# A change to a kernel

A Trainium2 kernel in Tile for eight cores. Each change is traced through the code before it is run; then its result is given, and at the end why.

## The inputs

From the reference program:

~~~python
kernel_name = 'mk_adaln_d1_jaxref_r4_f7cf9a'
~~~

The reference program's inputs, by name, type and shape, before any split over the cores:

~~~text
L0_attn_x: bfloat16 [4, 1024, 512]
L0_attn_ln1_g: bfloat16 [512]
L0_attn_ln1_b: bfloat16 [512]
L0_attn_ln2_g: bfloat16 [512]
L0_attn_ln2_b: bfloat16 [512]
L0_attn_tm_w: bfloat16 [512]
L0_attn_tm_u: bfloat16 [512]
L0_attn_tm_mu_r: bfloat16 [512]
L0_attn_tm_mu_k: bfloat16 [512]
L0_attn_tm_mu_v: bfloat16 [512]
L0_attn_tm_Wr: bfloat16 [512, 512]
L0_attn_tm_Wk: bfloat16 [512, 512]
L0_attn_tm_Wv: bfloat16 [512, 512]
L0_attn_tm_Wout: bfloat16 [512, 512]
L0_attn_cm_mu_r: bfloat16 [512]
L0_attn_cm_mu_k: bfloat16 [512]
L0_attn_cm_Wr: bfloat16 [512, 512]
L0_attn_cm_Wk: bfloat16 [512, 512]
L0_attn_cm_Wv: bfloat16 [512, 512]
L0_ffn_Wr: bfloat16 [8, 512]
L0_ffn_Wg: bfloat16 [8, 352, 512]
L0_ffn_Wu: bfloat16 [8, 352, 512]
L0_ffn_Wd: bfloat16 [8, 512, 352]
L0_ffn_Wsg: bfloat16 [704, 512]
L0_ffn_Wsu: bfloat16 [704, 512]
L0_ffn_Wsd: bfloat16 [512, 704]
L0_c: bfloat16 [4, 512]
L0_wmod: bfloat16 [512, 3072]
~~~

## The kernel

This version passes the check below. Parts that the changes do not touch are left out, as marked.

~~~python
import concourse.bass as bass
import concourse.tile as tile
from concourse import mybir
from concourse.libnrt import PhysicalAddress
from concourse.replica_groups import get_dma_mask_from_physical, logical_to_physical_core_id
BF = mybir.dt.bfloat16
F16 = mybir.dt.float16
F32 = mybir.dt.float32
I32 = mybir.dt.int32
U16 = mybir.dt.uint16
ALU = mybir.AluOpType
ACTF = mybir.ActivationFunctionType
# ... lines 13 to 16 left out
EPS = 1e-5
GROUPS = [list(range(8))]
R = 126
# ... lines 20 to 31 left out
def kernel(tc, ins, outs):
    nc = tc.nc
    out = outs[0]
    A = lambda n: ins["L0_attn_" + n]
    Fw = lambda n: ins["L0_ffn_" + n]
    V, S, G, PE, SP = nc.vector, nc.scalar, nc.gpsimd, nc.tensor, nc.sync
    import contextlib
    es = contextlib.ExitStack()
    with es:
        pool = lambda n, b=1: es.enter_context(tc.sbuf_pool(name=n, bufs=b))
        cp, wp, ap_, kp = pool("const"), pool("wts"), pool("act"), pool("work", 2)
        ps = es.enter_context(tc.psum_pool(name="ps", bufs=3))
        pt_cm = tc.psum_pool(name="pt", bufs=1)
        pt = pt_cm.__enter__()
        ep_cm = tc.sbuf_pool(name="early", bufs=1)
        ep = ep_cm.__enter__()
        mm = lambda: ps.tile([128, 512], F32, tag="mm", name="mm")
        ma = lambda: pt.tile([128, 512], F32, tag="ma", name="ma", bufs=2)
        tp = lambda: pt.tile([128, 1024], BF, tag="tp", name="tp", bufs=3)
        big = lambda i: ap_.tile([128, 4112], BF, tag=f"big{i}", name=f"big{i}")
        nat1 = ep.tile([128, 7, 256], BF, name="nat1")
        for i in range(3):
            S.dma_start(out=nat1[:, i, :], in_=A(TW[i])[:, :])
        wm = big(1)[:, 0:4096].rearrange("p (k n) -> p k n", k=4)
# ... lines 56 to 65 stand in the diff
        xin = A("x")
# ... lines 67 to 96 stand in the diff
        G.memset(ident[:], 0.0)
        G.affine_select(out=ident[:], in_=ident[:], compare_op=ALU.not_equal, fill=1.0, base=0,
# ... lines 99 to 105 stand in the diff
        G.memset(onesm[:], 1.0 / 512)
        mtab = cp.tile([128, 8, 5], F32, name="mtab")
        G.memset(mtab[:], 0.0)
        G.memset(mtab[:, 1:8:2, 0:1], 1.0)
        for b in range(4):
            G.memset(mtab[:, 2 * b:2 * b + 2, 1 + b:2 + b], 1.0)
# ... lines 112 to 117 stand in the diff
        G.memset(tri[:], 1.0)
        G.affine_select(out=tri[:], in_=tri[:], compare_op=ALU.is_gt, fill=0.0, base=0,
                        pattern=[[1, 128]], channel_multiplier=-1)
        io = lambda t, pat, **kw: G.iota(t, pat, allow_small_or_imprecise_dtypes=True, **kw)
        iota8 = cp.tile([128, 8], F32, name="iota8")
        io(iota8[:], [[1, 8]], base=0, channel_multiplier=0)
        base128 = cp.tile([128, 8], F32, name="base128")
        io(base128[:].rearrange("p (a b) -> p a b", a=4), [[256, 4], [R, 2]], base=0, channel_multiplier=0)
        it16 = cp.tile([128, 8, 16], BF, name="it16")
        io(it16[:], [[0, 8], [1, 16]], base=0, channel_multiplier=0)
        it64 = cp.tile([128, 64], BF, name="it64")
        io(it64[:], [[1, 64]], base=0, channel_multiplier=0)
        val4 = cp.tile([128, 2], F32, name="val4")
        io(val4[:], [[512, 2]], base=0, channel_multiplier=4)
        pidx = cp.tile([128, 1], I32, name="pidx")
        io(pidx[:], [[0, 1]], base=0, channel_multiplier=1)
        plo = cp.tile([128, 2], I32, name="plo")
        V.tensor_scalar(plo[:, 0:1], pidx[:], 15, None, ALU.bitwise_and)
        V.tensor_scalar(plo[:, 1:2], pidx[:], 4, None, ALU.arith_shift_right)
        plof = cp.tile([128, 2], F32, name="plof")
        V.tensor_copy(plof[:], plo[:])
        Qm = cp.tile([128, 128], F16, name="Qm")
        V.tensor_scalar(Qm[:], it16[:].rearrange("p a b -> p (a b)"), plof[:, 0:1], None, ALU.is_equal)
# ... lines 141 to 153 stand in the diff
                for j in range(2):
                    PE.transpose(p[:, (i * 2 + j) * 128:(i * 2 + j + 1) * 128], nat1[:, i, j * 128:(j + 1) * 128], ident[:])
            S.copy(src1[:].rearrange("p a b -> p (a b)"), p[:, 0:768])
        def src_2():
            p = tp()
# ... lines 159 to 170 stand in the diff
                for a in range(4):
                    PE.transpose(p[:, i * 352 + a * 88:i * 352 + (a + 1) * 88], natg[0:88, i, a, :], ident[0:88, 0:88])
            S.copy(src3[:, 0:704], p[:, 0:704])
            p = tp()
            for f, (f0, fn) in enumerate(FT):
# ... lines 176 to 181 stand in the diff
                    p = tp()
                    for kk in range(2):
                        k = k2_ * 2 + kk
# ... lines 185 to 203 stand in the diff
        for k in range(4):
            PE.transpose(pv[:, 2 * k:2 * k + 1], cown[:, k * 128:(k + 1) * 128], ident[0:1, 0:1])
        V.tensor_copy(ccol[:, :, 4], pv[:, 0:8:2])
        def c_all():
            pv = tp()
            for k in range(4):
                PE.transpose(pv[:, 4 * k:4 * k + 4], call[:, k * 128:(k + 1) * 128], ident[0:4, 0:4])
            V.tensor_copy(ccol[:, :, 0:4], pv[:, 0:16].rearrange("p (k v) -> p k v", k=4))
            S.activation(sg[:, :, 0:4], ccol[:, :, 0:4], ACTF.Sigmoid)
            V.tensor_mul(sc[:, :, 0:4], sg[:, :, 0:4], ccol[:, :, 0:4])
# ... lines 214 to 226 stand in the diff
            if name in vecA:
                i = vecA.index(name)
                return vcA[:, k, i:i + 1]
            i = vecB.index(name)
            return vcB[:, k, i:i + 1]
        ub = cp.tile([128, 4], F32, name="ub")
        def lhs1(w, ct, dt):
            o = w * 256 + (ct % 2) * 128
            return dst1[:, dt * 2 + ct // 2, o:o + 128]
        def lhs2(w, ct, dt):
            o = w * 256 + (ct % 2) * 128
            return dst2[:, dt * 2 + ct // 2, o:o + 128]
        def row2(w, ct):
# ... lines 240 to 252 stand in the diff
        S.activation(sg[:, :, 4], ccol[:, :, 4], ACTF.Sigmoid)
        sc = cp.tile([128, 4, 5], BF, name="sc")
        V.tensor_mul(sc[:, :, 4], sg[:, :, 4], ccol[:, :, 4])
        scb = cp.tile([128, 4, 128], BF, name="scb")
        V.tensor_copy(scb[:], sc[:, :, 4:5].to_broadcast([128, 4, 128]))
        def mod_row(src):
            p = mm()
# ... lines 260 to 308 stand in the diff
        h_sb = ap_.tile([128, 4, 512], BF, tag="h_sb", name="h_sb")
        hT = ap_.tile([128, 4, 514], BF, tag="hT", name="hT")
        xa = ap_.tile([128, 2052], BF, tag="xa", name="xa")[:, 0:2048].rearrange("p (t d) -> p t d", t=4)
        h2T = ap_.tile([128, 2052], BF, tag="h2T", name="h2T")[:].rearrange("p (k n) -> p k n", k=4)
        hraw = cp.tile([128, 4, 2], F32, name="hraw")
# ... lines 314 to 361 stand in the diff
            if g == 0:
                p = mm()
                for dt in range(4):
                    for ct in range(4):
# ... lines 366 to 385 stand in the diff
                S.activation(h2T[:, k, 1 + g * 256:257 + g * 256], pz[:, k * 256:(k + 1) * 256],
                             ACTF.Identity, bias=vc("ln2_b", k), scale=vc("ln2_g", k))
        ga = cp.tile([128, 512], BF, name="ga")
# ... lines 389 to 395 stand in the diff
            V.tensor_copy(mcol[:, 8:12], mv_[:, 4:8])
            V.tensor_scalar(mcol[:, 12:16], mv_[:, 8:12], 1.0, None, ALU.add)
            gs = cp.tile([128, 16], F32, name="gs")
            V.tensor_scalar(gs[:], mv_[:], 0.0, 2.0, ALU.is_ge, ALU.mult)
            V.tensor_scalar(gs[:], gs[:], -1.0, None, ALU.add)
            V.tensor_mul(mv_[:], mv_[:], gs[:])
            V.tensor_scalar(mv_[:], mv_[:], 0.25, None, ALU.max)
            V.tensor_mul(mv_[:], mv_[:], gs[:])
            V.tensor_copy(mcol[:, 16:20], mv_[:, 12:16])
            for dst, o in ((ga, 0), (gb, 12)):
                p = mm()
                for k in range(4):
                    dg = kp.tile([128, 128], BF, tag="dA", name="dg", bufs=4)
                    V.tensor_scalar(dg[:], ident[:], mv_[:, o + k:o + k + 1], None, ALU.mult)
                    PE.matmul(p[:, k * 128:(k + 1) * 128], onesb[:], dg[:], start=True, stop=True)
                S.copy(dst[:], p[:])
        k2 = ap_.tile([128, 4, 514], BF, tag="hT", name="k2")
        def s2(g):
            lo = g * 256
# ... lines 415 to 421 stand in the diff
                    PE.matmul(p[:, 0:256], lhs2(2, ct, dt), xk[:, ct, lo:lo + 256], start=(ct == 0), stop=(ct == 3))
                rk = kp.tile([128, 256], BF, tag="rk", name="rk")
                S.activation(rk[:], p[:, 0:256], ACTF.Relu)
                V.tensor_mul(k2[:, dt, lo:lo + 256], rk[:], rk[:])
            pz = tp()
            for u in range(2):
                tt = g * 2 + u
                tk = slice(tt * 128, (tt + 1) * 128)
                p = ma()
                for ct in range(4):
                    PE.matmul(r4(p), xr[:, ct, tk], row2(1, ct), start=(ct == 0), stop=(ct == 3))
                r2 = kp.tile([128, 512], BF, tag="r2", name="r2")
                S.activation(r2[:], p[:], ACTF.Sigmoid)
                p = mm()
                for ct in range(4):
                    PE.matmul(r4(p), k2[:, ct, tk], row2(3, ct), start=(ct == 0), stop=(ct == 3))
                V.tensor_mul(r2[:], r2[:], ga[:])
                t = kp.tile([128, 512], BF, tag="t2", name="t2")
# ... lines 440 to 446 stand in the diff
                S.activation(hms[g][:, :, k], pz[:, k * 256:(k + 1) * 256],
                             ACTF.Identity, bias=mcol[:, 8 + k:9 + k], scale=mcol[:, 12 + k:13 + k])
        def router(g):
            hm = hms[g]
            t_ = lambda shape, dt_, name: ap_.tile(shape, dt_, name=f"{name}{g}")
            p = mm()
            for u in range(2):
# ... lines 454 to 465 left out
            for c in range(2):
                V.tensor_tensor(M[:, c], iota8[:].unsqueeze(1).to_broadcast([128, 2, 8]),
                                ixf[:, :, c:c + 1].to_broadcast([128, 2, 8]), ALU.is_equal)
            Ms = t_([128, 2, 8], BF, "Ms")
            V.tensor_add(Ms[:], M[:, 0], M[:, 1])
            p = mm()
# ... lines 472 to 478 left out
            cnt = t_([128, 9], F32, "cnt")
            V.tensor_scalar(cnt[:, 0:8], posn[:, 16:24], 1.0, float(R), ALU.max, ALU.min)
            V.reduce_max(cnt[:, 8:9], posn[:, 16:24], axis=AXX)
            cnti = t_([128, 9], I32, "cnti")
            V.tensor_copy(cnti[:], cnt[:])
            ov = t_([128, 16], F32, "ov")
            V.tensor_scalar(ov[:], posn[:, 0:16], R - 0.5, 4096.0, ALU.is_ge, ALU.mult)
            V.tensor_add(ov[:], ov[:], posn[:, 0:16])
            pb = t_([128, 2, 8], F32, "pb")
            V.tensor_add(pb[:], ov[:].rearrange("p (u e) -> p u e", u=2), base128[:].unsqueeze(1).to_broadcast([128, 2, 8]))
# ... lines 489 to 509 left out
            V.tensor_scalar(s4[:], sl[:], 1023.0, 2.0, ALU.min, ALU.mult)
            rb = t_([128, 4, 8], F16, "rb")
            V.tensor_mul(rb[:], s4[:].unsqueeze(2).to_broadcast([128, 4, 8]), R8[:].unsqueeze(1).to_broadcast([128, 4, 8]))
# ... lines 513 to 516 left out
            V.tensor_sub(d[:], m8[:], m8[:, :, 0:1].to_broadcast([128, 2, 8]))
            e1 = t_([128, 2, 8], F32, "e1")
            e2 = t_([128, 2, 8], F32, "e2")
            S.activation(e1[:], d[:], ACTF.Sigmoid)
            S.activation(e2[:], d[:], ACTF.Sigmoid, scale=-1.0)
# ... lines 522 to 527 left out
            V.tensor_mul(w[:], e1[:, :, 0:2], sm2[:].unsqueeze(2).to_broadcast([128, 2, 2]))
            return dict(M=M, w=w, cnt=cnt, cnti=cnti, idx=idx)
        def overflow(rr, fp):
            most = cp.tile([128, 1], F32, name="most")
            V.tensor_max(most[:], rr[0]["cnt"][:, 8:9], rr[1]["cnt"][:, 8:9])
            mosti = cp.tile([128, 1], I32, name="mosti")
# ... lines 534 to 536 left out
            with tc.If(flag > R):
                for g in range(2):
                    dense(g, rr[g], fp, (bases, x1)[g])
        def dense(g, r, fp, base):
# ... lines 541 to 543 left out
                V.tensor_mul(wf[:], r["M"][:, 0], r["w"][:, :, 0:1].to_broadcast([128, 2, 8]))
                V.tensor_mul(wg[:], r["M"][:, 1], r["w"][:, :, 1:2].to_broadcast([128, 2, 8]))
                V.tensor_add(wf[:], wf[:], wg[:])
                acc = [kp.tile([128, 512], F32, tag="dl", name="acc") for u in range(2)]
                for u in range(2):
                    V.memset(acc[u][:], 0.0)
                for e in range(8):
                    gu = fp.tile([128, 3, 256], BF, tag="fgu", name="fgu")
                    for f, (f0, fn) in enumerate(FT):
                        pg, pu = mm(), mm()
                        for k in range(4):
                            PE.matmul(pg[0:fn, 0:256], dst4[:, e, k * 352 + f0:k * 352 + f0 + fn], hm[:, :, k], start=(k == 0), stop=(k == 3))
                        for k in range(4):
                            PE.matmul(pu[0:fn, 0:256], dst4[:, e, 1408 + k * 352 + f0:1408 + k * 352 + f0 + fn], hm[:, :, k], start=(k == 0), stop=(k == 3))
                        sl = fp.tile([128, 256], BF, tag="fsl", name="fsl")
                        S.activation(sl[0:fn, :], pg[0:fn, 0:256], ACTF.Silu)
                        V.tensor_mul(gu[0:fn, f, :], sl[0:fn, :], pu[0:fn, 0:256])
# ... lines 561 to 567 stand in the diff
                    V.tensor_add(base[:, g * 2 + u, :], base[:, g * 2 + u, :], acc[u][:])
                V.memset(r["w"][:], 0.0)
        def shared(g):
            hm = hms[g]
            gu = late.tile([128, 2, 3, 256], BF, tag="sgu", name=f"sgu{g}")
            for hh in range(2):
                for f, (f0, fn) in enumerate(FT):
                    pp = mm()
                    for j in range(2):
                        for k in range(4):
                            PE.matmul(pp[0:fn, j * 256:(j + 1) * 256], dst3[:, k * 2 + hh, j * 352 + f0:j * 352 + f0 + fn], hm[:, :, k], start=(k == 0), stop=(k == 3))
                    sl = late.tile([128, 256], BF, tag="sl", name="sl", bufs=2)
                    S.activation(sl[0:fn, :], pp[0:fn, 0:256], ACTF.Silu)
                    V.tensor_mul(gu[0:fn, hh, f, :], sl[0:fn, :], pp[0:fn, 256:512])
            for u in range(2):
                tt = g * 2 + u
                p = mm()
                for hh in range(2):
                    for f, (f0, fn) in enumerate(FT):
                        PE.matmul(r4(p), gu[0:fn, hh, f, u * 128:(u + 1) * 128], dst3[0:fn, hh:8:2, 704 + f * 128:704 + (f + 1) * 128],
                                  start=(hh == 0 and f == 0), stop=(hh == 1 and f == 2))
                t = kp.tile([128, 512], BF, tag="t2", name="t2")
                V.tensor_mul(t[:], p[:], gb[:])
                V.tensor_add(bases[:, tt, :], t[:], x1[:, tt, :])
        def sparse(g, r, banks):
# ... lines 593 to 599 stand in the diff
                    G.indirect_copy(hgp[:], hm[:], r["idx"][:, e * 8:e * 8 + 16], i_know_this_is_slow=True)
                hg = hgp[:, (e % 2) * R:(e % 2) * R + R, :]
                ye = y[:, :, :, e // 2, (e % 2) * R:(e % 2) * R + R]
                n = nc.values_load(r["cnti"][0:1, e:e + 1], engines=[ET.PE], min_val=1, max_val=R,
                                   skip_runtime_bounds_check_because="clamped to 1..R by max and min")
                r0, r1 = PE.shape_register(g * 16 + 2 * e), PE.shape_register(g * 16 + 2 * e + 1)
                PE.move_shape([r0, r1], [[(4, n)], [(1, n)]])
                pg, pu, py = banks[2 * (e % 2)], banks[2 * (e % 2) + 1], banks[4]
                for j, p in enumerate((pg, pu)):
                    for f, (f0, fn) in enumerate(FT):
                        for k in range(4):
                            PE.matmul(p[:, f * R:(f + 1) * R].shape_from_register(r1),
                                      dst4[:, e, j * 1408 + k * 352 + f0:j * 1408 + k * 352 + f0 + 128],
                                      hg[:, :, k].shape_from_register(r0), start=(k == 0), stop=(k == 3))
                sl = late.tile([128, 3 * R], BF, tag="esl", name="esl", bufs=2)
                S.activation(sl[:], pg[:, 0:3 * R], ACTF.Silu)
                gu = late.tile([128, 3, R], BF, tag="egu", name="egu", bufs=2)
                V.tensor_mul(gu[:].rearrange("p f n -> p (f n)"), sl[:], pu[:, 0:3 * R])
# ... lines 618 to 624 stand in the diff
                                 mcol[:, 16:20].rearrange("p (j i) -> p j i", j=2).unsqueeze(3).to_broadcast([128, 2, 2, R]))
                else:
                    for dt in range(4):
                        S.activation(ye[:, dt // 2, dt % 2, :], py[:, dt * R:(dt + 1) * R], ACTF.Identity, scale=mcol[:, 16 + dt:17 + dt])
            return yt
        def picks(g, r, yt):
            ys = []
            for j in range(2):
                t = late.tile([128, 512, 2], BF, tag=f"ysel{j}", name="ysel")
                G.indirect_copy(t[:], yt[:, j * 2048:(j + 1) * 2048].rearrange("p (n i) -> p n i", i=2), r["idx"][:, 64:96], i_know_this_is_slow=True)
                ys.append(t)
            return ys
        def combine(g, r, ys):
            for u in range(2):
                tt = g * 2 + u
                pp = []
                for c in range(2):
                    p = mm()
                    o = (c * 2 + u) * 128
                    for k in range(4):
                        PE.matmul(p[:, k * 128:(k + 1) * 128], ys[k // 2][:, o:o + 128, k % 2], ident[:], start=True, stop=True)
                    pp.append(p)
# ... lines 647 to 677 stand in the diff
        late = es.enter_context(tc.sbuf_pool(name="late", bufs=1))
        late_mod()
        x1 = late.tile([128, 4, 512], BF, name="x1")
        hms = [late.tile([128, 256, 4], BF, name=f"hm{g}") for g in range(2)]
        land = nc.dram_tensor("land", [8, 4, 128, 512], BF)
        bases = ap_.tile([128, 4, 512], BF, tag="h_sb", name="bases")
        s2(0)
        r0 = router(0)
        s2(1)
        r1 = router(1)
        outA = ap_.tile([128, 2052], BF, tag="xa", name="outA")
        outT = [outA[:, t * 512:(t + 1) * 512] for t in range(4)]
        pt_cm.__exit__(None, None, None)
        pb = es.enter_context(tc.psum_pool(name="pb", bufs=1))
        banks = [pb.tile([128, 512], F32, name=f"bank{i}") for i in range(5)]
# ... lines 693 to 700 stand in the diff
            def send(g):
                for arm in tc.SwitchCoreId([ET.Pool, ET.SP]):
                    rank = arm.logical % 8
                    dst = logical_to_physical_core_id(arm.logical - rank, arm.node_id_4)
                    pa = PhysicalAddress.from_phys(dst, node_id=arm.node_id_4)
                    if rank == 0:
                        if g == 0:
                            cc.wait_entry_barrier(synchronizes=[land[:, :, :, :]])
                        due = sum(get_dma_mask_from_physical(logical_to_physical_core_id(arm.logical + i, arm.node_id_4), dst).bit_count()
                                  for i in range(1, 8))
                        for tt in (2 * g, 2 * g + 1):
                            cc.wait_inc(cc.sems[tt], due, acquire=[land[:, tt, :, :]])
                            SP.dma_start(out=of[0, tt], in_=outT[tt])
                            SP.dma_start(out=of[1:8, tt], in_=land[1:8, tt, :, :])
                    else:
                        mask = get_dma_mask_from_physical(arm.pa.phys, dst)
                        for tt in (2 * g, 2 * g + 1):
                            cc.remote_dma(land[rank, tt, :, :], outT[tt], remote_sem=cc.sems[tt],
                                          pid=pa.pnc, routing_id=pa.rid, dma_engine_mask=mask)
# ... lines 720 to 723 left out
            shared(1)
            combine(1, r1, p1)
            send(1)
~~~

## The check

Each version is built for the chip and then run in the instruction-level simulator with its race detector on. The run must end, and the outputs must be finite and agree with the reference within bounds. A version can fail by a data race, a semaphore race, a deadlock, NaN or inf, wrong values, a read of memory that it has not written, or a refusal by the build. The simulator fills memory that was never written with NaN and refuses most reads of bytes that still belong to an earlier tile. Tile gives a tile its slot at its first write; tiles of one tag take their slots in the order in which the code first writes them, while other ready work may be reordered; a deadlock over slots is found when the kernel is built.

## Change 1, to the kernel above

~~~diff
--- before.py
+++ after.py
@@ -56,10 +56,11 @@
         wmod = ins["L0_wmod"][:, :].rearrange("(k p) n -> p k n", p=128)
         S.dma_start(out=wm[:, :, 512:1024], in_=wmod[:, :, 512:1024])
         S.dma_start(out=wm[:, :, 0:512], in_=wmod[:, :, 0:512])
-        rows = ep.tile([128, 512], BF, name="rows")
-        vrowA, vrowB = rows[32:40, :], rows[64:76, :]
+        vrowA = ep.tile([6, 512], BF, name="vrowA")
+        vrowB = ep.tile([12, 512], BF, name="vrowB")
         cown = kp.tile([1, 512], BF, tag="z", name="cown")
-        call = kp.tile([4, 512], BF, tag="z", name="call")
+        xhr = kp.tile([2, 512], BF, tag="z", name="xhr")
+        call = ep.tile([4, 512], BF, name="call")
         pid = nc.sync.partition_id()
         SP.dma_start(out=cown[:], in_=ins["L0_c"][bass.ds(pid // 2, 1), :])
         x_sb = ap_.tile([128, 4, 512], BF, name="x_sb")
@@ -67,30 +68,27 @@
         for g in range(2):
             SP.dma_start(out=x_sb[:, 2 * g:2 * g + 2, :],
                          in_=xin[0, bass.ds((pid % 2) * 512 + g * 256, 256), :].rearrange("(t p) d -> p t d", p=128))
-        SP.dma_start(out=call[:], in_=ins["L0_c"][:, :])
+        SP.dma_start(out=xhr[:], in_=xin[0, bass.ds((pid % 2) * 510, 2), :])
         vecA = ("ln1_g", "ln1_b", "tm_mu_r", "tm_mu_k", "tm_mu_v", "tm_u")
         vecB = ("ln2_g", "ln2_b", "cm_mu_r", "cm_mu_k")
         for i, v in enumerate(vecA):
             SP.dma_start(out=vrowA[i:i + 1, :], in_=A(v)[:].unsqueeze(0))
-        SP.dma_start(out=vrowA[6:8, :], in_=xin[0, bass.ds((pid % 2) * 510, 2), :])
         for i in range(3, 7):
             SP.dma_start(out=nat1[:, i, :], in_=A(TW[i])[:, :])
-        wms = big(0)[:, 0:1024].rearrange("p (k n) -> p k n", k=4)
-        SP.dma_start(out=wms, in_=wmod[:, :, bass.ds(pid * 256 + 1024, 256)])
         ns = ap_.tile([128, 2052], BF, tag="xa", name="ns")
         natg = ns[:, 0:1024].rearrange("p (i a n) -> p i a n", i=2, a=4)
         natsd = ns[:, 1024:1376]
         for i, w in enumerate(("Wsg", "Wsu")):
             SP.dma_start(out=natg[0:88, i], in_=Fw(w)[:, :].rearrange("(a p) n -> p a n", p=88))
         SP.dma_start(out=natsd, in_=Fw("Wsd")[:, :])
+        SP.dma_start(out=call[:], in_=ins["L0_c"][:, :])
+        wms = ep.tile([128, 4, 256], BF, name="wms")
+        SP.dma_start(out=wms[:], in_=wmod[:, :, bass.ds(pid * 256 + 1024, 256)])
         natm = ep.tile([88, 2, 4, 512], BF, name="natm")
         natd = ap_.tile([128, 2052], BF, tag="h2T", name="natd")[:, 0:1408].rearrange("p (a n) -> p a n", a=4)
         for i, w in enumerate(("Wg", "Wu")):
             SP.dma_start(out=natm[:, i], in_=Fw(w)[0, :, :].rearrange("(a p) n -> p a n", p=88))
         SP.dma_start(out=natd, in_=Fw("Wd")[0, :, :].rearrange("(a p) n -> p a n", p=128))
-        for i, v in enumerate(vecB):
-            SP.dma_start(out=vrowB[i:i + 1, :], in_=A(v)[:].unsqueeze(0))
-        SP.dma_start(out=vrowB[4:12, :], in_=Fw("Wr")[:, :])
         zerob = cp.tile([128, 128], BF, name="zerob")
         G.memset(zerob[:], 0.0)
         ident = cp.tile([128, 128], BF, name="ident")
@@ -99,7 +97,7 @@
                         pattern=[[-1, 128]], channel_multiplier=1)
         pw = mm()
         warmup = lambda n: [PE.matmul(pw[:, 0:128], zerob[:], zerob[:], start=True, stop=True) for _ in range(n)]
-        warmup(36)
+        warmup(30)
         mhalf = cp.tile([128, 8], F32, name="mhalf")
         G.memset(mhalf[:], -0.5)
         onesm = cp.tile([128, 128], F32, name="onesm")
@@ -112,6 +110,9 @@
         masks = cp.tile([128, 5], F32, name="masks")
         SP.dma_start(out=masks[:], in_=mtab[:].rearrange("p a b -> p (a b)")[:, bass.ds(pid * 5, 5)])
         maskc = masks[:, 0:1]
+        for i, v in enumerate(vecB):
+            SP.dma_start(out=vrowB[i:i + 1, :], in_=A(v)[:].unsqueeze(0))
+        SP.dma_start(out=vrowB[4:12, :], in_=Fw("Wr")[:, :])
         onesb = cp.tile([128, 128], BF, name="onesb")
         G.memset(onesb[:], 1.0)
         tri = cp.tile([128, 128], BF, name="tri")
@@ -141,13 +142,15 @@
         R8 = cp.tile([128, 8], F32, name="R8")
         V.tensor_scalar(R8[:], iota8[:], plof[:, 1:2], None, ALU.is_equal)
         src1 = ep.tile([128, 3, 256], BF, name="src1")
-        src2 = ep.tile([128, 1032], BF, name="src2")
-        src3 = ep.tile([128, 1088], BF, name="src3")
-        src4 = ep.tile([128, 4352], BF, name="src4")
+        src2 = ep.tile([128, 1024], BF, name="src2")
+        src3 = ep.tile([128, 1096], BF, name="src3")
+        src4 = ep.tile([128, 2848], BF, name="src4")
+        src5 = ep.tile([128, 1536], BF, name="src5")
         dst1 = wp.tile([128, 8, 768], BF, name="dst1")
-        dst2 = wp.tile([128, 8, 1032], BF, name="dst2")
-        dst3 = wp.tile([128, 8, 1088], BF, name="dst3")
-        dst4 = wp.tile([128, 8, 4352], BF, name="dst4")
+        dst2 = wp.tile([128, 8, 1024], BF, name="dst2")
+        dst3 = wp.tile([128, 8, 1096], BF, name="dst3")
+        dst4 = wp.tile([128, 8, 2848], BF, name="dst4")
+        dst5 = wp.tile([128, 8, 1536], BF, name="dst5")
         def src_1():
             p = tp()
             for i in range(3):
@@ -159,12 +162,7 @@
             for i in range(4):
                 for j in range(2):
                     PE.transpose(p[:, (i * 2 + j) * 128:(i * 2 + j + 1) * 128], nat1[:, 3 + i, j * 128:(j + 1) * 128], ident[:])
-            S.copy(src2[:, 0:1024], p[:])
-            p = mm()
-            for ct in range(2):
-                for k in range(4):
-                    PE.matmul(p[:, ct * 4:ct * 4 + 4], wms[:, k, ct * 128:(ct + 1) * 128], sc[:, k, 0:4], start=(k == 0), stop=(k == 3))
-            V.tensor_copy(src2[:, 1024:1032], p[:, 0:8])
+            S.copy(src2[:], p[:])
         def src_3():
             p = tp()
             for i in range(2):
@@ -176,6 +174,11 @@
                 PE.transpose(p[0:fn, f * 128:(f + 1) * 128], natsd[:, f0:f0 + fn], ident[:])
             S.copy(src3[:, 704:960], p[:, 0:256])
             S.copy(src3[0:96, 960:1088], p[0:96, 256:384])
+            p = mm()
+            for ct in range(2):
+                for k in range(4):
+                    PE.matmul(p[:, ct * 4:ct * 4 + 4], wms[:, k, ct * 128:(ct + 1) * 128], sc[:, k, 0:4], start=(k == 0), stop=(k == 3))
+            S.copy(src3[:, 1088:1096], p[:, 0:8])
         def src_4():
             for i in range(2):
                 for k2_ in range(2):
@@ -185,19 +188,21 @@
                         for a in range(4):
                             PE.transpose(p[:, kk * 352 + a * 88:kk * 352 + (a + 1) * 88], natm[:, i, a, k * 128:(k + 1) * 128], ident[0:88, 0:88])
                     S.copy(src4[:, i * 1408 + k2_ * 704:i * 1408 + (k2_ + 1) * 704], p[:, 0:704])
+        def src_5():
             for f, (f0, fn) in enumerate(FT):
                 p = tp()
                 for dt in range(4):
                     PE.transpose(p[0:fn, dt * 128:(dt + 1) * 128], natd[:, dt, f0:f0 + fn], ident[:])
-                S.copy(src4[0:fn, 2816 + f * 512:2816 + (f + 1) * 512], p[0:fn, 0:512])
+                S.copy(src5[0:fn, f * 512:(f + 1) * 512], p[0:fn, 0:512])
         G.memset(src3[96:128, 960:1088], 0.0)
-        G.memset(src4[96:128, 2816 + 1024:4352], 0.0)
+        G.memset(src4[:, 2816:2848], 0.0)
+        G.memset(src5[96:128, 1024:1536], 0.0)
         warm = cp.tile([128, 1], F32, name="warm")
         S.activation(warm[:], mhalf[:, 0:1], ACTF.Sigmoid)
         src_1()
-        warmup(40)
         ccol = cp.tile([128, 4, 5], F32, name="ccol")
-        vcA = cp.tile([128, 4, 8], F32, name="vcA")
+        vcA = cp.tile([128, 4, 6], F32, name="vcA")
+        xhc = cp.tile([128, 4, 2], F32, name="xhc")
         vcB = cp.tile([128, 4, 4], F32, name="vcB")
         wrT = cp.tile([128, 4, 8], BF, name="wrT")
         pv = tp()
@@ -214,13 +219,18 @@
         def vecs_a():
             pv = tp()
             for k in range(4):
-                PE.transpose(pv[:, k * 8:k * 8 + 8], vrowA[:, k * 128:(k + 1) * 128], ident[32:40, 32:40])
-            V.tensor_copy(vcA[:], pv[:, 0:32].rearrange("p (k v) -> p k v", k=4))
+                PE.transpose(pv[:, k * 6:k * 6 + 6], vrowA[:, k * 128:(k + 1) * 128], ident[0:6, 0:6])
+            V.tensor_copy(vcA[:], pv[:, 0:24].rearrange("p (k v) -> p k v", k=4))
             V.tensor_scalar(ub[:], vcA[:, :, 5], 18.420680743952367, None, ALU.add)
+        def halo_cols():
+            pv = tp()
+            for k in range(4):
+                PE.transpose(pv[:, k * 2:k * 2 + 2], xhr[:, k * 128:(k + 1) * 128], ident[0:2, 0:2])
+            V.tensor_copy(xhc[:], pv[:, 0:8].rearrange("p (k v) -> p k v", k=4))
         def vecs_b():
             pv = tp()
             for k in range(4):
-                PE.transpose(pv[:, k * 12:k * 12 + 12], vrowB[:, k * 128:(k + 1) * 128], ident[64:76, 64:76])
+                PE.transpose(pv[:, k * 12:k * 12 + 12], vrowB[:, k * 128:(k + 1) * 128], ident[0:12, 0:12])
             V.tensor_copy(vcB[:], pv[:, 0:48].rearrange("p (k v) -> p k v", k=4)[:, :, 0:4])
             V.tensor_copy(wrT[:], pv[:, 0:48].rearrange("p (k v) -> p k v", k=4)[:, :, 4:12])
         def vc(name, k):
@@ -240,13 +250,13 @@
             o = w * 256 + (ct % 2) * 128
             return dst2[:, ct // 2:8:2, o:o + 128]
         r4 = lambda p: p[:].rearrange("p (a b) -> p a b", a=4)
-        cc_cm = tc.collective(replica_groups=GROUPS, shared_outs=[dst1[:], dst2[:], dst3[:], dst4[:]], sems=8)
+        cc_cm = tc.collective(replica_groups=GROUPS, shared_outs=[dst1[:], dst2[:], dst3[:], dst4[:], dst5[:]], sems=10)
         cc1 = cc_cm.__enter__()
         def gather(i, d, s_):
             sap = s_[:].rearrange("p a b -> p (a b)") if len(s_.shape) == 3 else s_[:]
             inc = cc1.remote_dma_broadcast_einops(d[:], sap, remote_sem=cc1.sems[i], repeat="R p f -> S p R f",
-                                                  local_sem=cc1.sems[4 + i])
-            cc1.wait_inc(cc1.sems[4 + i], G.remote_dma_broadcast_local_sem_inc, acquire_for_writing=[s_[:]])
+                                                  local_sem=cc1.sems[5 + i])
+            cc1.wait_inc(cc1.sems[5 + i], G.remote_dma_broadcast_local_sem_inc, acquire_for_writing=[s_[:]])
             cc1.wait_inc(cc1.sems[i], inc, acquire=[d[:]])
         gather(0, dst1, src1)
         sg = cp.tile([128, 4, 5], F32, name="sg")
@@ -260,49 +270,51 @@
             for k in range(4):
                 PE.matmul(p[:], scb[:, k, :], src[:, k, :], start=(k == 0), stop=(k == 3))
             return p
-        def mod_cols(dst, src):
-            p = mm()
-            for j in range(4):
+        def mod_cols():
+            pv = tp()
+            for i, t in enumerate((s_bc, a_bc)):
                 for k in range(4):
-                    PE.matmul(p[:, j:j + 1], src[:, k, j * 128:(j + 1) * 128], sc[:, k, 4:5], start=(k == 0), stop=(k == 3))
-            V.tensor_copy(dst, p[:, 0:4])
+                    PE.transpose(pv[:, (i * 4 + k) * 2:(i * 4 + k) * 2 + 1], t[0:1, k * 128:(k + 1) * 128], ident[0:1, 0:1])
+            V.tensor_copy(mcol[:, 0:8], pv[:, 0:16:2])
         s_bc = ep.tile([128, 512], BF, name="s_bc")
         a_bc = ep.tile([128, 512], BF, name="a_bc")
-        def stats2(srcs):
-            mv = kp.tile([128, 2, 2], F32, tag="mv", bufs=4, name="mv")
+        def stats2(srcs, halo=None, n=0):
+            mv = kp.tile([128, 4, 2], F32, tag="mv", bufs=4, name="mv")
+            hmean = None
+            if halo is not None:
+                e = kp.tile([128, 4, 4], F32, tag="he", name="he")
+                V.tensor_copy(e[:, :, 0:n], halo)
+                V.tensor_mul(e[:, :, n:2 * n], e[:, :, 0:n], e[:, :, 0:n])
+                p = mm()
+                for k in range(4):
+                    PE.matmul(p[:, 0:2 * n], onesm[:], e[:, k, 0:2 * n], start=(k == 0), stop=(k == 3))
             for u in range(2):
                 st = kp.tile([128, 6], F32, tag="st", bufs=6, name="st")
                 V.bn_stats(st[:], srcs[u])
                 V.bn_aggr(mv[:, u, :], st[:])
-            rs = kp.tile([128, 2], F32, tag="rs", bufs=4, name="rs")
-            G.tensor_scalar(rs[:], mv[:, :, 1], EPS, None, ALU.add)
-            G.tensor_tensor(rs[:], rs[:], mhalf[:, 0:2], ALU.pow)
-            return mv, rs
+                if u == 0 and halo is not None:
+                    hmean = kp.tile([128, 4], F32, tag="hm_", name="hm_")
+                    V.tensor_copy(hmean[:, 0:2 * n], p[:, 0:2 * n])
+                    q = kp.tile([128, 2], F32, tag="hq", name="hq")
+                    V.tensor_mul(q[:, 0:n], hmean[:, 0:n], hmean[:, 0:n])
+                    V.tensor_sub(mv[:, 2:2 + n, 1], hmean[:, n:2 * n], q[:, 0:n])
+            rs = kp.tile([128, 4], F32, tag="rs", bufs=4, name="rs")
+            G.tensor_scalar(rs[:, 0:2 + n], mv[:, 0:2 + n, 1], EPS, None, ALU.add)
+            G.tensor_tensor(rs[:, 0:2 + n], rs[:, 0:2 + n], mhalf[:, 0:2 + n], ALU.pow)
+            return mv, rs, hmean
         def apply2(dsts, srcs, mr_):
-            mv, rs = mr_
+            mv, rs = mr_[0:2]
             nm = kp.tile([128, 1], F32, tag="nm", bufs=4, name="nm")
             V.scalar_tensor_tensor(nm[:], mv[:, 1, 0:1], -1.0, rs[:, 1:2], ALU.mult, ALU.mult)
             S.activation(dsts[1], srcs[1], ACTF.Identity, bias=nm[:], scale=rs[:, 1:2])
             V.tensor_scalar(dsts[0], srcs[0], mv[:, 0, 0:1], rs[:, 0:1], ALU.subtract, ALU.mult)
-        def norm2(dsts, srcs):
-            apply2(dsts, srcs, stats2(srcs))
-        def halo_norm(dst, src, n):
-            e = kp.tile([128, 4, 4], F32, tag="he", name="he")
-            V.tensor_copy(e[:, :, 0:n], src)
-            V.tensor_mul(e[:, :, n:2 * n], e[:, :, 0:n], e[:, :, 0:n])
-            p = mm()
-            for k in range(4):
-                PE.matmul(p[:, 0:2 * n], onesm[:], e[:, k, 0:2 * n], start=(k == 0), stop=(k == 3))
-            m = kp.tile([128, 4], F32, tag="hm_", name="hm_")
-            V.tensor_copy(m[:, 0:2 * n], p[:, 0:2 * n])
-            q = kp.tile([128, 2], F32, tag="hq", name="hq")
-            V.tensor_mul(q[:, 0:n], m[:, 0:n], m[:, 0:n])
-            V.tensor_sub(q[:, 0:n], m[:, n:2 * n], q[:, 0:n])
-            G.tensor_scalar(q[:, 0:n], q[:, 0:n], EPS, None, ALU.add)
-            G.tensor_tensor(q[:, 0:n], q[:, 0:n], mhalf[:, 0:n], ALU.pow)
+        def apply_halo(dst, src, n, mr_, sc_, of_):
+            rs, m = mr_[1:3]
             z = kp.tile([128, 4, 2], F32, tag="hz", name="hz")
             V.tensor_sub(z[:, :, 0:n], src, m[:, 0:n].unsqueeze(1).to_broadcast([128, 4, n]))
-            V.tensor_mul(dst, z[:, :, 0:n], q[:, 0:n].unsqueeze(1).to_broadcast([128, 4, n]))
+            V.tensor_mul(z[:, :, 0:n], z[:, :, 0:n], rs[:, 2:2 + n].unsqueeze(1).to_broadcast([128, 4, n]))
+            V.tensor_mul(z[:, :, 0:n], z[:, :, 0:n], sc_.to_broadcast([128, 4, n]))
+            V.tensor_add(dst, z[:, :, 0:n], of_.to_broadcast([128, 4, n]))
         def transposed(pz, z, u):
             for k in range(4):
                 PE.transpose(pz[:, k * 256 + u * 128:k * 256 + (u + 1) * 128], z[:, k * 128:(k + 1) * 128], ident[:])
@@ -314,48 +326,58 @@
         zt2 = lambda: kp.tile([128, 2, 512], BF, tag="z", name="z", bufs=2)
         def ln0(g):
             z = h_sb[:, 2 * g:2 * g + 2, :]
-            norm2([z[:, u, :] for u in range(2)], [x_sb[:, g * 2 + u, :] for u in range(2)])
-            return z
-        def s1a(g, z):
+            srcs = [x_sb[:, g * 2 + u, :] for u in range(2)]
+            st = stats2(srcs, *((xhc[:], 2) if g == 0 else ()))
+            apply2([z[:, u, :] for u in range(2)], srcs, st)
+            return z, st
+        zt = cp.tile([128, 4, 2], F32, name="zt")
+        def s1a(g, zs):
+            z, st0 = zs
             pz = tp()
+            if g == 0:
+                apply_halo(hraw[:], xhc[:], 2, st0, mcol[:, 4:8].unsqueeze(2), mcol[:, 0:4].unsqueeze(2))
             V.tensor_mul(z, z, a_bc[:].unsqueeze(1).to_broadcast([128, 2, 512]))
             V.tensor_add(z, z, s_bc[:].unsqueeze(1).to_broadcast([128, 2, 512]))
             z1 = zt2()
-            norm2([z1[:, u, :] for u in range(2)], [h_sb[:, g * 2 + u, :] for u in range(2)])
+            srcs = [h_sb[:, g * 2 + u, :] for u in range(2)]
+            st = stats2(srcs, *((hraw[:], 2) if g == 0 else ()))
+            apply2([z1[:, u, :] for u in range(2)], srcs, st)
+            if g == 0:
+                apply_halo(zt[:], hraw[:], 2, st, vcA[:, :, 0:1], vcA[:, :, 1:2])
+                V.tensor_scalar(hT[:, :, 0:2], zt[:], maskc, None, ALU.mult)
             for u in range(2):
                 transposed(pz, z1[:, u], u)
             for k in range(4):
                 S.activation(hT[:, k, 2 + g * 256:258 + g * 256], pz[:, k * 256:(k + 1) * 256],
                              ACTF.Identity, bias=vc("ln1_b", k), scale=vc("ln1_g", k))
-        zt = cp.tile([128, 4, 2], F32, name="zt")
-        def halo_a():
-            halo_norm(zt[:], vcA[:, :, 6:8], 2)
-            V.tensor_mul(zt[:], zt[:], mcol[:, 4:8].unsqueeze(2).to_broadcast([128, 4, 2]))
-            V.tensor_add(hraw[:], zt[:], mcol[:, 0:4].unsqueeze(2).to_broadcast([128, 4, 2]))
-        def halo_b():
-            halo_norm(zt[:], hraw[:], 2)
-            V.tensor_mul(zt[:], zt[:], vcA[:, :, 0:1].to_broadcast([128, 4, 2]))
-            V.tensor_add(zt[:], zt[:], vcA[:, :, 1:2].to_broadcast([128, 4, 2]))
-            V.tensor_scalar(hT[:, :, 0:2], zt[:], maskc, None, ALU.mult)
-        def mixes(dsts, srcT, mus, lo, n, soff):
+        def mixes(dsts, srcT, mus, lo, n, soff, ways):
             dl = kp.tile([128, 4, 258], BF, tag="dl", name="dl")
-            for k in range(4):
-                cur, prv = srcT[:, k, lo + soff:lo + soff + n], srcT[:, k, lo + soff - 1:lo + soff - 1 + n]
-                V.tensor_sub(dl[:, k, 0:n], cur, prv)
-                for d, mu in zip(dsts, mus):
-                    V.scalar_tensor_tensor(d[:, k, lo:lo + n], dl[:, k, 0:n], vc(mu, k), prv, ALU.mult, ALU.add)
+            cur = [srcT[:, k, lo + soff:lo + soff + n] for k in range(4)]
+            prv = [srcT[:, k, lo + soff - 1:lo + soff - 1 + n] for k in range(4)]
+            for k in range(4):
+                V.tensor_sub(dl[:, k, 0:n], cur[k], prv[k])
+            for d, mu, way in zip(dsts, mus, ways):
+                for k in range(4):
+                    if way == "S":
+                        S.activation(d[:, k, lo:lo + n], dl[:, k, 0:n], ACTF.Identity, scale=vc(mu, k))
+            for d, mu, way in zip(dsts, mus, ways):
+                for k in range(4):
+                    if way == "S":
+                        V.tensor_add(d[:, k, lo:lo + n], d[:, k, lo:lo + n], prv[k])
+                    else:
+                        V.scalar_tensor_tensor(d[:, k, lo:lo + n], dl[:, k, 0:n], vc(mu, k), prv[k], ALU.mult, ALU.add)
         def s1b(g):
             lo, n = (0, 257) if g == 0 else (257, 256)
-            mixes((xr, xk, xv), hT, ("tm_mu_r", "tm_mu_k", "tm_mu_v"), lo, n, 1)
+            mixes((xk, xr, xv), hT, ("tm_mu_k", "tm_mu_r", "tm_mu_v"), lo, n, 1, "VSS")
             for dt in range(4):
                 pr, pk, pv_ = mm(), mm(), ma()
-                for w, (p, src) in enumerate(((pr, xr), (pk, xk), (pv_, xv))):
+                for w, p, src in ((1, pk, xk), (0, pr, xr), (2, pv_, xv)):
                     for ct in range(4):
                         PE.matmul(p[:, 0:n], lhs1(w, ct, dt), src[:, ct, lo:lo + n], start=(ct == 0), stop=(ct == 3))
+                ks_ = kp.tile([128, 257], BF, tag="sk", name="sk")
+                S.activation(ks_[:, 0:n], pk[:, 0:n], ACTF.Sigmoid, bias=ub[:, dt:dt + 1])
                 rs_ = kp.tile([128, 257], BF, tag="sr", name="sr")
                 S.activation(rs_[:, 0:n], pr[:, 0:n], ACTF.Sigmoid)
-                ks_ = kp.tile([128, 257], BF, tag="sk", name="sk")
-                S.activation(ks_[:, 0:n], pk[:, 0:n], ACTF.Sigmoid, bias=ub[:, dt:dt + 1])
                 vs_ = kp.tile([128, 257], BF, tag="sv", name="sv")
                 V.tensor_mul(vs_[:, 0:n], pv_[:, 0:n], ks_[:, 0:n])
                 V.tensor_mul(rw[:, dt, lo:lo + n], vs_[:, 0:n], rs_[:, 0:n])
@@ -366,20 +388,25 @@
                         PE.matmul(p[:, dt:dt + 1], lhs2(0, ct, dt), rw[:, ct, 0:1], start=(ct == 0), stop=(ct == 3))
                 xah = cp.tile([128, 4, 1], F32, name="xah")
                 V.tensor_add(xah[:, :, 0], hraw[:, :, 1], p[:, 0:4])
-                zh = cp.tile([128, 4, 1], F32, name="zh")
-                halo_norm(zh[:], xah[:], 1)
-                V.tensor_mul(zh[:], zh[:], vcB[:, :, 0:1])
-                V.tensor_add(zh[:], zh[:], vcB[:, :, 1:2])
-                V.tensor_scalar(h2T[:, :, 0:1], zh[:], maskc, None, ALU.mult)
             pz = tp()
+            pp = []
             for u in range(2):
                 tt = g * 2 + u
                 p = ma()
                 for ct in range(4):
-                    PE.matmul(r4(p), rw[:, ct, 1 + tt * 128:129 + tt * 128], row2(0, ct), start=(ct == 0), stop=(ct == 3))
-                V.tensor_add(xa[:, tt, :], p[:], h_sb[:, tt, :])
+                    PE.matmul(r4(p), rw[:, ct, 1 + tt * 128:129 + tt * 128], row2(0, ct), start=(ct == 0), stop=False)
+                PE.matmul(p[:], ident[:], h_sb[:, tt, :], start=False, stop=True)
+                pp.append(p)
             z1 = zt2()
-            norm2([z1[:, u, :] for u in range(2)], [xa[:, g * 2 + u, :] for u in range(2)])
+            srcs = [p[:] for p in pp]
+            st = stats2(srcs, *((xah[:], 1) if g == 0 else ()))
+            apply2([z1[:, u, :] for u in range(2)], srcs, st)
+            if g == 0:
+                zh = cp.tile([128, 4, 1], F32, name="zh")
+                apply_halo(zh[:], xah[:], 1, st, vcB[:, :, 0:1], vcB[:, :, 1:2])
+                V.tensor_scalar(h2T[:, :, 0:1], zh[:], maskc, None, ALU.mult)
+            for u in range(2):
+                S.copy(xa[:, g * 2 + u, :], pp[u][:])
             for u in range(2):
                 transposed(pz, z1[:, u], u)
             for k in range(4):
@@ -389,7 +416,7 @@
         gb = cp.tile([128, 512], BF, name="gb")
         def late_mod():
             mr = cp.tile([128, 8, 2, 4], F32, name="mr")
-            V.tensor_mul(mr[:], dst2[:, :, 1024:1032].rearrange("p r (t b) -> p r t b", t=2),
+            V.tensor_mul(mr[:], dst3[:, :, 1088:1096].rearrange("p r (t b) -> p r t b", t=2),
                          masks[:, 1:5].unsqueeze(1).unsqueeze(1).to_broadcast([128, 8, 2, 4]))
             mv_ = cp.tile([128, 16], F32, name="mvl")
             V.reduce_sum(mv_[:], mr[:].rearrange("p r t b -> p (r t) b"), axis=AXX)
@@ -415,7 +442,7 @@
             for tt in (2 * g, 2 * g + 1):
                 G.tensor_tensor(xa[:, tt, :], xa[:, tt, :], ga[:], ALU.mult)
                 G.tensor_tensor(xa[:, tt, :], xa[:, tt, :], x_sb[:, tt, :], ALU.add)
-            mixes((xr, xk), h2T, ("cm_mu_r", "cm_mu_k"), lo, 256, 1)
+            mixes((xk, xr), h2T, ("cm_mu_k", "cm_mu_r"), lo, 256, 1, "VS")
             for dt in range(4):
                 p = mm()
                 for ct in range(4):
@@ -440,7 +467,8 @@
                 V.tensor_mul(t[:], p[:], r2[:])
                 V.tensor_add(x1[:, tt, :], t[:], xa[:, tt, :])
             z1 = zt2()
-            norm2([z1[:, u, :] for u in range(2)], [x1[:, g * 2 + u, :] for u in range(2)])
+            srcs = [x1[:, g * 2 + u, :] for u in range(2)]
+            apply2([z1[:, u, :] for u in range(2)], srcs, stats2(srcs))
             for u in range(2):
                 transposed(pz, z1[:, u], u)
             for k in range(4):
@@ -561,7 +589,7 @@
                     for u in range(2):
                         p = mm()
                         for f, (f0, fn) in enumerate(FT):
-                            PE.matmul(p[:], gu[0:fn, f, u * 128:(u + 1) * 128], dst4[0:fn, e, 2816 + f * 512:2816 + (f + 1) * 512], start=(f == 0), stop=(f == 2))
+                            PE.matmul(p[:], gu[0:fn, f, u * 128:(u + 1) * 128], dst5[0:fn, e, f * 512:(f + 1) * 512], start=(f == 0), stop=(f == 2))
                         V.scalar_tensor_tensor(acc[u][:], p[:], wf[:, u, e:e + 1], acc[u][:], ALU.mult, ALU.add)
                 for u in range(2):
                     V.tensor_mul(acc[u][:], acc[u][:], gb[:])
@@ -593,7 +621,8 @@
             hm = hms[g]
             yt = big(g)
             y = yt[:, 0:4096].rearrange("p (j a n i) -> p j i a n", j=2, a=4, i=2)
-            G.memset(yt[:, 0:4096].rearrange("p (a n i) -> p a n i", a=8, i=2)[:, :, 2 * R:256, :], 0.0)
+            G.tensor_scalar(yt[:, 0:4096].rearrange("p (a n i) -> p a (n i)", a=8, i=2)[:, :, 4 * R:512],
+                            r["cnt"][:, 0:8].unsqueeze(2).to_broadcast([128, 8, 512 - 4 * R]), 0.0, None, ALU.mult)
             for e in range(8):
                 if e % 2 == 0:
                     hgp = late.tile([128, 2 * R, 4], BF, tag="hg", name="hg", bufs=2)
@@ -618,7 +647,7 @@
                 for dt in range(4):
                     for f, (f0, fn) in enumerate(FT):
                         PE.matmul(py[:, dt * R:(dt + 1) * R].shape_from_register(r1),
-                                  dst4[:, e, 2816 + f * 512 + dt * 128:2816 + f * 512 + (dt + 1) * 128],
+                                  dst5[:, e, f * 512 + dt * 128:f * 512 + (dt + 1) * 128],
                                   gu[:, f, :].shape_from_register(r1), start=(f == 0), stop=(f == 2))
                 if e % 2 == 0:
                     V.tensor_mul(ye, py[:, 0:4 * R].rearrange("p (j i n) -> p j i n", j=2, i=2),
@@ -647,31 +676,28 @@
                 t = kp.tile([128, 512], F32, tag="dl", name="cmb")
                 V.scalar_tensor_tensor(t[:], pp[0][:], r["w"][:, u, 0:1], bases[:, tt, :], ALU.mult, ALU.add)
                 V.scalar_tensor_tensor(outT[tt], pp[1][:], r["w"][:, u, 1:2], t[:], ALU.mult, ALU.add)
+        mcol = cp.tile([128, 20], F32, name="mcol")
+        halo_cols()
         zz = [ln0(g) for g in range(2)]
         S.activation(a_bc[:], mod_row(wm[:, :, 512:1024])[:], ACTF.Identity, bias=1.0)
         S.copy(s_bc[:], mod_row(wm[:, :, 0:512])[:])
+        mod_cols()
         vecs_a()
-        mcol = cp.tile([128, 20], F32, name="mcol")
-        mod_cols(mcol[:, 0:4], wm[:, :, 0:512])
-        mod_cols(mcol[:, 4:8], wm[:, :, 512:1024])
-        V.tensor_scalar(mcol[:, 4:8], mcol[:, 4:8], 1.0, None, ALU.add)
-        with tc.high_priority():
-            halo_a()
-            s1a(0, zz[0])
-            halo_b()
+        s1a(0, zz[0])
+        src_2()
+        gather(1, dst2, src2)
         s1a(1, zz[1])
         c_all()
-        src_2()
-        gather(1, dst2, src2)
+        src_3()
+        gather(2, dst3, src3)
         xrk = big(0)[:].rearrange("p (a k n) -> p a k n", a=2, k=4)
         xvr = big(1)[:].rearrange("p (a k n) -> p a k n", a=2, k=4)
         xr, xk, xv, rw = xrk[:, 0], xrk[:, 1], xvr[:, 0], xvr[:, 1]
-        vecs_b()
-        src_3()
-        gather(2, dst3, src3)
         src_4()
         gather(3, dst4, src4)
-        cc_cm.__exit__(None, None, None)
+        src_5()
+        gather(4, dst5, src5)
+        vecs_b()
         s1b(0)
         s1b(1)
         ep_cm.__exit__(None, None, None)
@@ -693,8 +719,9 @@
         for b in banks:
             PE.matmul(b[:], zerob[:], x_sb[:, 0, :], start=True, stop=True)
         of = out[:, :, :].rearrange("b t d -> (b t) d").rearrange("(r t p) d -> r t p d", r=8, t=4)
+        shared(0)
         y0 = sparse(0, r0, banks)
-        shared(0)
+        cc_cm.__exit__(None, None, None)
         p0 = picks(0, r0, y0)
         overflow((r0, r1), late)
         with tc.collective(replica_groups=GROUPS, shared_outs=[land[:, :, :, :]], sems=4) as cc:
~~~

### Trace

1. The hunks, in order.
   - `rows` becomes `vrowA` and `vrowB` in `ep`. `xhr` takes kp tag `z`. `call` and `wms` move to `ep`.
   - The SP loads are reordered and `warmup` is shortened.
   - src/dst 2, 3 and 4 are resized, and `src5`/`dst5` are added. The `wms` matmuls move into `src_3`.
   - `halo_cols` is added. The collective has `sems=10`, with local semaphores at `5 + i`.
   - `mod_cols` becomes transposes. `stats2` and `apply_halo` fold in the halo. `mixes` is split over V and S.
   - `s1b` adds `h_sb` by an identity matmul and holds two `ma` tiles.
   - `late_mod` reads `dst3`, and the expert code reads `dst5`.
   - The zeroing in `sparse` becomes `G.tensor_scalar`.
   - The main order changes, and `cc_cm.__exit__` moves after `sparse(0)`.

2. Tag `z` has two slots. `cown` takes the first and `xhr` the second. The z1 of `s1a(0)` needs `cown` released, whose last readers are the early `pv` transposes. The z1 of `s1a(1)` needs `xhr` released, and `halo_cols()` reads it before `ln0`. Neither waits on a later tile.

3. Gathers: i runs 0 to 4, with remote semaphores 0..4 and local ones 5..9, so ten are used and none is shared. Each source has `acquire_for_writing=[s_[:]]`, so `ep` bytes are not reused under a broadcast in flight. Every `d` is acquired inside `gather`, so readers ahead of the moved exit still follow an acquire. `send` likewise reads `land` inside its own collective.

4. Are the source columns all written? `src3`: 0:704, 704:960, 960:1088 (rows 0:96 copied, 96:128 memset) and 1088:1096 by `S.copy`. `src4`: the copies end at 2816 and the memset covers 2816:2848. The furthest expert read is j=1, k=3, f0=256, which is 2720:2848, exactly the end. `src5`: f=0 and f=1 are full, and f=2 has rows 0:96 plus the memset of rows 96:128. All bytes have a writer.

5. Does `src_3` read `sc[:, :, 0:4]` too early? `c_all()` now stands before `src_3()`, and `src_2` no longer reads it. `late_mod` takes 1088:1096 as `(t b)`, matching `ct * 4`. Closed.

6. `mod_cols` writes columns 0,2,..,14 with single-column transposes. The Trainium skill's PSUM page says that an odd last slot of a 2-byte transpose is paired with zero. Only the unread odd columns take that zero, because `pv[:, 0:16:2]` skips them. Columns 0..3 are the shift and 4..7 the scale, whose 1.0 is already in `a_bc`.

7. Halo statistics, n=2: `mv` rows 0 and 1 come from `bn_aggr`, and rows 2:4 of component 1 from `tensor_sub`. The G read of `mv[:, 0:4, 1]` is covered. n=1 reads 0:3 and n=0 reads 0:2. `m` and `rs` reach `apply_halo` through `mr_[1:3]`. Tag `hm_` has two slots, and `st0` is read in `s1a(0)` before that trip's second one is needed. `rs` has four slots for the four calls up to `s1a(1)`, whose uses are over before the fifth.

8. `s1b`: the group starts at ct=0, adds ct=1..3, then `PE.matmul(p[:], ident[:], h_sb[:, tt, :], start=False, stop=True)` over the same 512 columns. That adds h_sb. Both `ma` slots are held until `S.copy(xa...)`; the halo uses `mm` and the transposes use `tp`, so no cycle forms. S reads `pp[1]` while V reads `pp[0]`, in different banks, and Tile serialises same-bank accesses by two engines.

9. `mixes`: `xr` and `xv` are written by S, then added in place by V. `dl` and `d` are tracked tiles. In `sparse`, the view covers 504:512 of each of eight 512-wide blocks, the same 8 elements as 2R:256 by 2. `cnt` is clamped to 1..126, so the product is zero. The operands lie in SBUF, which G may access.

10. Slot reuse: `natd` (tag h2T) is read in `src_5`, before `h2T` is written in `s1b(0)`. `ns` is read in `src_3`, before `xa`. `bases` follows the last h_sb matmul. Each release is earlier in code order.

11. Space is the remaining question, as `ep` grows. Its bytes: nat1 3584, vrowA, vrowB and call 3072, wms 2048, natm 8192, src1 1536, src2 2048, src3 2192 padded to 2208, src4 5696, src5 3072, s_bc and a_bc 2048. Sum 33504. Before: 3584+1024+8192+1536+2080+2176+8704+2048 = 29344. Growth 4160.

12. `wp`: 12288+16384+17536+45568+24576 = 116352, against 115840. The printed tiles of `ap_`: 2×8224 + 2×4096 + 3×4128 = 37024. `kp`: z 4096, dl 4160, sr/sk/sv 3264, dA 1024, rk 1024, r2 2048, t2 2048, small statistics tags about 896; 18560. The printed `cp` tiles, padded to 32, come to 6944.

13. Total: 33504+116352+37024+18560+6944 = 212384. The Trainium skill's SBUF page gives about 208 KiB usable, so about 450 bytes remain. The router's tiles lie in `ap_`, which stays open across `ep`. Printed per g: Ms 32 and cnt, cnti, ov, pb, rb, e1, e2 at 64 each, 480; for two groups 960. That makes 213344, over the limit even without the left-out ones. The old total was 207712 plus the same router tiles, so roughly 4 KiB was free for those and the left-out ones.

14. Does `late` matter instead? x1 4096, hm 4096, sgu 3072, sl 1024, hg 4032, esl 1536, egu 1536, ysel 4096 and the fgu/fsl pair 2048 give about 25.5 KB, below `ep`, so `ep` sets the peak. The overrun depends on each open pool keeping room for all its tags. If slots are placed only while live, router tiles, `ga` and `gb` arrive after `ep` closes and the sum fits.

15. Semaphores, reads, values and orders close in steps 2 to 10. The one place that does not close is the space of `ep` beside the resident pools, over the limit by the printed tiles. The expected first failure is a refusal for lack of space, with real doubt about how pools are laid out. Should it pass, the riskiest access is the read of `dst3[:, :, 1088:1096]`, closed by gather 2's acquire.

Verdict before the run: the build refuses it (chance of passing: 46 in 100).

### Result

The version was refused by the build.

~~~text
ValueError: Not enough space for pool "early" with 32.71875 kb per partition, max_allocated=0 in MemoryType.SB. There was 29.78125 kb per partition left
Pool allocated at kernel.py:53
~~~

## Trying a fix

Steps 11 and 13 found it: the 33504 bytes of `ep` are the message's 32.71875 kb, against 29.78125 kb left, so 3008 bytes are missing. `natm` fits `big(0)`, which this change left empty until `s1b(0)`, so `wms` and `call` can stay in `ep`.

~~~diff
--- before.py
+++ after.py
@@ -85,5 +85,5 @@
         wms = ep.tile([128, 4, 256], BF, name="wms")
         SP.dma_start(out=wms[:], in_=wmod[:, :, bass.ds(pid * 256 + 1024, 256)])
-        natm = ep.tile([88, 2, 4, 512], BF, name="natm")
+        natm = big(0)[0:88, 0:4096].rearrange("p (i a n) -> p i a n", i=2, a=4)
         natd = ap_.tile([128, 2052], BF, tag="h2T", name="natd")[:, 0:1408].rearrange("p (a n) -> p a n", a=4)
         for i, w in enumerate(("Wg", "Wu")):
~~~

`ep` falls by 8192 to 25312 bytes, under the 30496 left, and `ap_` does not grow. The new risk is slot order: `xrk` is created before `src_4` reads `natm`, but first written in `s1b(0)`, after those reads, as `natd` and `h2T` already do. The refusal may have hidden faults in the moved collective exit or the ten semaphores; passing is somewhat likelier than not. Chance of passing: 66 in 100.

The patched version passed the check.

The run confirms that the 8192 bytes freed by moving `natm` are enough, and that the slot order of `big(0)`, the later collective exit and the ten semaphores pass the check; the patched version was not run on a chip. The patch cures the fault. It adds an order: the first writes of `xrk` now wait for `src_4`'s reads of `natm`. Moving `wms` and `call` into `big(0)` instead would free 3072 bytes, untested.

## Why change 1 failed

The deciding rule is in the message: a pool must fit as a whole in what the other open pools leave per partition. A tile of few partitions still reserves its bytes on all 128; the message's size for `early` agrees with step 11's sum, which counts the small-row tiles in full.

Before the change, `rows` held `vrowA` and `vrowB` in the same 1024 bytes at different partitions, `call` shared `kp` tag `z`, and `wms` lay in `big(0)`. That kept `early` small.

On a chip. The build refuses this version, so no program exists and nothing reaches a chip.

The trace in hindsight. The forecast was right. Step 11 decided it with the exact sum of `ep`, and step 13 set that sum against the limit.

Step 13 reached the overrun with 960 printed router bytes. Without them and the left-out tiles it had about 34,000 bytes for `early`, where the message gives 30496; the router tiles and left-out lines account for about 3,500. Its "roughly 4 KiB was free for those and the left-out ones" is a slip: about 212,800 less 207712 is about 5,100 bytes for both, and about 4,100 for the left-out ones alone. Step 4 used `f0=256`, whose `FT` is not printed.

Step 14's doubt, "If slots are placed only while live", is settled: the message weighs the whole pool against the space left. The refused build did not reach the closings of the other steps; the patched version did, and it passed.

To carry over. When a change adds, splits, enlarges or moves tiles, add up the whole pool that holds them in bytes per partition, with each tag at its largest padded tile times its slots and a tile of few partitions counted in full, and set it beside the full size of all pools open at the same time.
